# A change to a kernel

A Trainium2 kernel in raw Bass. Each change is traced through the code before it is run; then its result is given, and at the end why.

## The inputs

From the reference program:

~~~python
kernel_name = 'mk_conv_seq_d4_conv_nchw96_r2_73770f'
~~~

The reference program's inputs, by name, type and shape:

~~~text
x: float32 [8, 48, 64, 64]
L0_conv_r_m: float32 []
L0_conv_wh_m: float32 [48, 5]
L0_conv_ww_m: float32 [48, 5]
L0_conv_r_l: float32 []
L0_conv_wh_l: float32 [48, 5]
L0_conv_ww_l: float32 [48, 5]
L0_conv_w_fuse: float32 [48, 48]
L0_conv_bnf_g: float32 [48]
L0_conv_bnf_b: float32 [48]
L0_conv_bnf_m: float32 [48]
L0_conv_bnf_v: float32 [48]
L0_conv_dg_wh: float32 [48, 3]
L0_conv_dg_ww: float32 [48, 3]
L0_conv_dg_g: float32 [48]
L0_conv_dg_b: float32 [48]
L0_conv_dg_m: float32 [48]
L0_conv_dg_v: float32 [48]
L0_conv_act_a: float32 [48]
L0_conv_ca_w1: float32 [8, 48]
L0_conv_ca_g: float32 [8]
L0_conv_ca_b: float32 [8]
L0_conv_ca_m: float32 [8]
L0_conv_ca_v: float32 [8]
L0_conv_ca_a: float32 [8]
L0_conv_ca_wh: float32 [48, 8]
L0_conv_ca_ww: float32 [48, 8]
L1_conv_w_f: float32 [192, 96, 3, 3]
L1_conv_b_f: float32 [192]
L1_conv_w_b: float32 [192, 96, 3, 3]
L1_conv_b_b: float32 [192]
L1_conv_w_proj: float32 [48, 96]
L1_conv_gamma: float32 [48]
L1_conv_beta: float32 [48]
L2_conv_w_f: float32 [192, 96, 3, 3]
L2_conv_b_f: float32 [192]
L2_conv_w_b: float32 [192, 96, 3, 3]
L2_conv_b_b: float32 [192]
L2_conv_w_proj: float32 [48, 96]
L2_conv_gamma: float32 [48]
L2_conv_beta: float32 [48]
L3_conv_w1: float32 [288, 48]
L3_conv_g1: float32 [288]
L3_conv_b1: float32 [288]
L3_conv_m1: float32 [288]
L3_conv_v1: float32 [288]
L3_conv_wd: float32 [288, 1, 3, 3]
L3_conv_gd: float32 [288]
L3_conv_bd: float32 [288]
L3_conv_md: float32 [288]
L3_conv_vd: float32 [288]
L3_conv_w2: float32 [48, 288]
L3_conv_g2: float32 [48]
L3_conv_b2: float32 [48]
L3_conv_m2: float32 [48]
L3_conv_v2: float32 [48]
~~~

## The kernel

This version passes the check below. Parts that the changes do not touch are left out, as marked.

~~~python
import concourse.bass as bass
from concourse import mybir
from contextlib import ExitStack
import numpy as np
F32 = mybir.dt.float32
F32R = mybir.dt.float32r
I32 = mybir.dt.int32
ALU = mybir.AluOpType
ACT = mybir.ActivationFunctionType
AX = mybir.AxisListType
B, C, H, W = 8, 48, 64, 64
P = 128
HALF = 64
HB = B // 2
PAIRS = C // 2
BW = B * W
WP = W + 2
# ... lines 18 to 39 left out
def peeled(eng, count, body):
    body(0)
    with eng.Fori(1, count) as k:
        body(k)
def axial_filters(nc, D, hs):
    ctx = ExitStack()
    NS = 4
    with ctx:
# ... lines 48 to 51 left out
        def sem(name):
            sems.append(nc.alloc_semaphore(name))
            return sems[-1]
# ... lines 55 to 66 left out
        xc = sb("xc", [P, NS, 2, HB, H])
# ... lines 68 to 86 left out
        with nc.Block() as block:
            @block.sync
            def _(sp):
                sp.dma_start(taps[:, :], D["tap_table"]).then_inc(loaded, 16)
                sp.dma_start(tapc[:, :], D["tap_consts"]).then_inc(loaded, 16)
                def load(pair, s):
                    sp.dma_start(xr[:, s, :], D["x_rows"][pair]).then_inc(x_in[s], 16)
                    sp.dma_start(xc[:, s], D["x_cols"][pair].rearrange("p (a b y) -> p a b y", a=2, b=HB)
                                 ).then_inc(x_in[s], 16)
                def step(k, last=False):
                    for s in range(NS):
# ... lines 98 to 106 left out
                        for q, name in enumerate(("mixed", "edged")):
# ... lines 108 to 110 left out
                with sp.Fori(0, PAIRS // NS - 1) as k:
# ... lines 112 to 137 left out
            def _(dve):
# ... lines 139 to 145 left out
                nc.vector.tensor_tensor(shift[:, :], radius[:, :], tapc[:, 0:1], ALU.mult).then_inc(hat_steps, 1)
                dve.wait_ge(hat_steps, 5)
                nc.vector.tensor_scalar(dist[:, 1, :], dist[:, 0, :], shift[:, 0:1], None, ALU.subtract).then_inc(hat_steps, 1)
                dve.wait_ge(hat_steps, 6)
                nc.vector.tensor_scalar(dist[:, 0, :], dist[:, 1, :], -1.0, 1.0, ALU.mult, ALU.add).then_inc(hat_steps, 1)
                nc.vector.tensor_scalar(dist[:, 2, :], dist[:, 1, :], 1.0, None, ALU.add).then_inc(hat_steps, 1)
                dve.wait_ge(hat_steps, 8)
                nc.vector.tensor_tensor(dist[:, 1, :], dist[:, 0, :], dist[:, 2, :], ALU.min).then_inc(hat_steps, 1)
                dve.wait_ge(hat_steps, 9)
                nc.vector.tensor_scalar(hat[:, :], dist[:, 1, :], 0.0, None, ALU.max).then_inc(hat_ready, 1)
                for n in range(1, NG, 2):
                    dve.wait_ge(built, n + 1)
                    g = groups[n]
                    nc.vector.tensor_copy(filt[:, :, g[0]:g[0] + len(g)],
                                          ps[n % BANKS][:, 0:COLS * len(g)].rearrange("p (i c) -> p c i", c=COLS)
                                          ).then_inc(kept_d, 1)
                dve.wait_ge(kept_a, n_act)
                dve.wait_ge(kept_d, n_dve)
                def copy_pair(pair, s):
                    for q in range(2):
                        for h in range(2):
                            lo = h * HALF
                            nc.vector.tensor_copy(fy[lo:lo + HALF, s, q, lo:lo + HALF].unsqueeze(1),
                                                  filt[lo:lo + HALF, bass.ds(pair + q * PAIRS, 1), :])
                            last = nc.vector.tensor_copy(fx[lo:lo + HALF, s, :, q, lo:lo + HALF],
                                                         filt[q * HALF:(q + 1) * HALF, bass.ds(2 * pair + YCOLS, 2), :])
                    last.then_inc(pair_copied, 1)
                def step(k, last=False):
                    for s in range(NS):
                        dve.wait_ge(filtered, 2 * NS * k + 2 * s + 2)
                        wait(dve, stored[s], 32 * k)
                        nc.vector.tensor_copy(stage[:, s, :, 1, :], ps[2 * s + 1][:, :].rearrange("p (q n) -> p q n", q=2)
                                              ).then_inc(staged_d, 1)
                        if not last:
                            copy_pair(NS * k + (s + NS), s)
                for s in range(NS):
                    copy_pair(s, s)
                step(0)
                with dve.Fori(1, PAIRS // NS - 1) as k:
                    step(k)
                step(PAIRS // NS - 1, last=True)
            @block.tensor
            def _(pe):
                pe.wait_ge(loaded, 32)
                pe.wait_ge(hat_ready, 1)
                for n, g in enumerate(groups):
                    if n >= BANKS:
                        m = n - BANKS
                        pe.wait_ge(kept_d if m % 2 else kept_a, m // 2 + 1)
                    for r, i in enumerate(g):
                        for h in range(2):
                            rows = slice(32 * h, 32 * h + 32)
                            mm = nc.tensor.matmul(ps[n % BANKS][h * HALF:(h + 1) * HALF, r * COLS:(r + 1) * COLS],
                                                  hat[rows, H - 1 - i:2 * H - 1 - i], taps[rows, :], start=(r == 0), stop=True,
                                                  skip_group_check=True)
                    mm.then_inc(built, 1)
                pe.wait_ge(kept_a, n_act)
                pe.wait_ge(kept_d, n_dve)
                def step(k):
                    for s in range(NS):
                        wait(pe, x_in[s], 32 * k + 32)
                        wait(pe, pair_copied, NS * k + s + 1)
                        for i in range(2):
                            bank = ps[2 * s + i]
                            wait(pe, staged_d if i else staged_a, NS * k + s - (NS - 1))
                            for q in range(2):
                                nc.tensor.matmul(bank[:, q * BW // 2:(q + 1) * BW // 2], fy[:, s, q, :],
                                                 xr[:, s, i * BW // 2:(i + 1) * BW // 2],
                                                 start=(q == 0), stop=False, skip_group_check=True)
                            for b in range(HB // 2):
                                for h in range(2):
                                    out = bank[h * HALF:(h + 1) * HALF, :].rearrange("p (q b n) -> p q b n", q=2, n=P)
                                    mm = nc.tensor.matmul(out[:, :, b, :], xc[:, s, h, i * HB // 2 + b, :],
                                                          fx[:, s, h, :, :].rearrange("p q n -> p (q n)"),
                                                          start=False, stop=True, skip_group_check=True)
                            mm.then_inc(filtered, 1)
                peeled(pe, PAIRS // NS, step)
def mix_and_attend(nc, D, hs, out_rows):
    ctx = ExitStack()
    K = HALF + C
    UNIT = 4
    UNITS = H // UNIT
# ... lines 228 to 233 stand in the diff
        def sb(name, shape, dt=F32):
            return ctx.enter_context(nc.sbuf_tensor(name, shape, dt))
        def sem(name):
            sems.append(nc.alloc_semaphore(name))
            return sems[-1]
        kept = hs[:, 0:H // 2, :].rearrange("p a n -> p (a n)").rearrange("p (u n) -> p u n", n=UC)
        mixed = sb("mixed_sb", [P, NL, UC])
        edged = sb("edged_sb", [P, NL, UC])
        scaled = sb("scaled", [P, 2, UC])
        total = sb("total", [P, 2, UC])
        wf = sb("wf", [P, P])
        par = sb("par", [P, 9])
        half_power = sb("half_power", [P, 2])
        var = sb("var", [P, 2])
        rs = sb("rs", [P, 2])
        scale = sb("scale", [P, 2])
        shift = sb("shift_bn", [P, 4])
        slope = sb("slope", [P, 1])
        means = sb("means", [P, H * HB])
        w1 = sb("ca_w1", [P, P])
        wg = sb("ca_wg", [P, 2, HALF])
        cpar = sb("ca_par", [P, 5])
        tmp = sb("ca_tmp", [P, 4])
        cs = sb("ca_cs", [P, 3])
        ps = [ctx.enter_context(nc.psum_tensor(f"mxps{i}", [P, BW], F32)) for i in range(4)]
        ps_mean = ctx.enter_context(nc.psum_tensor("ps_mean", [P, BW], F32))
        ps_gate = ctx.enter_context(nc.psum_tensor("ps_gate", [P, BW], F32))
        z = mixed[:, 0:2, :].rearrange("p a n -> p (a n)").rearrange("p (a n) -> p a n", n=BW)
        gate = mixed[:, 2, 0:BW].rearrange("p (a n) -> p a n", a=2)
        loaded = sem("m_loaded")
        steps = sem("m_steps")
        consts = sem("m_consts")
        x_in = [sem(f"m_x_in{s}") for s in range(NL)]
        zero_m, zero_e = sem("m_zero_mixed"), sem("m_zero_edged")
        multiplied = sem("m_multiplied")
        affine = sem("m_affine")
        added = sem("m_added")
        negs = sem("m_negs")
        done = sem("m_done")
        summed = sem("m_summed")
        columns = sem("m_columns")
        squeezed = sem("c_squeezed")
        normed = sem("c_normed")
        zneg = sem("c_zneg")
        zdone = sem("c_zdone")
        widened = sem("c_widened")
# ... lines 280 to 285 stand in the diff
                body(u, u)
            with eng.Fori(1, UNITS // NL) as k:
                for s in range(NL):
                    body(k * NL + s, s)
        with nc.Block() as block:
            @block.sync
            def _(sp):
                for tile, name in ((wf, "w_fuse_T"), (par, "mix_params"), (w1, "ca_w1_T"), (cpar, "ca_params")):
                    sp.dma_start(tile[:, :], D[name]).then_inc(loaded, 16)
                sp.dma_start(wg[:, :, :], D["ca_wg_T"]).then_inc(loaded, 16)
                def load(u, s):
                    u = held(sp, u)
                    if isinstance(u, int) and u < NL:
                        sp.wait_ge(zero_m, u + 1)
                        sp.wait_ge(zero_e, u + 1)
                    else:
                        sp.wait_ge(added, held(sp, u - (NL - 1)))
                    for q, tile in (("mixed_c", mixed), ("edged_c", edged)):
                        for h in range(2):
                            sp.dma_start(tile[h * HALF:h * HALF + C, s, :].rearrange("p (y n) -> p y n", y=UNIT),
# ... lines 306 to 312 stand in the diff
                sp.wait_ge(stored, 32 * UNITS)
            @block.gpsimd
            def _(pool):
                for s in range(NL):
                    pool.memset(edged[:, s, :], 0.0).then_inc(zero_e, 1)
                pool.memset(half_power[:, :], -0.5).then_inc(steps, 1)
                pool.wait_ge(loaded, 80)
                pool.tensor_scalar(var[:, :], par[:, 3:8:4], EPS, 0.0, ALU.add, ALU.add).then_inc(steps, 1)
                pool.wait_ge(steps, 2)
                pool.tensor_tensor(rs[:, :], var[:, :], half_power[:, :], ALU.pow).then_inc(steps, 1)
                pool.wait_ge(steps, 3)
                pool.tensor_tensor(scale[:, :], rs[:, :], par[:, 0:5:4], ALU.mult).then_inc(steps, 1)
                pool.wait_ge(steps, 4)
                pool.tensor_tensor(shift[:, 0:2], par[:, 2:7:4], scale[:, :], ALU.mult).then_inc(steps, 1)
                pool.wait_ge(steps, 5)
                pool.tensor_tensor(shift[:, 2:4], par[:, 1:6:4], shift[:, 0:2], ALU.subtract).then_inc(steps, 1)
                pool.wait_ge(steps, 6)
                pool.tensor_tensor(shift[:, 0:1], shift[:, 2:3], shift[:, 3:4], ALU.add).then_inc(consts, 1)
                pool.tensor_scalar(slope[:, :], par[:, 8:9], -1.0, 1.0, ALU.mult, ALU.add).then_inc(consts, 1)
                pool.tensor_scalar(tmp[:, 0:1], cpar[:, 3:4], EPS, 0.0, ALU.add, ALU.add).then_inc(steps, 1)
                pool.wait_ge(steps, 7)
                pool.tensor_tensor(tmp[:, 1:2], tmp[:, 0:1], half_power[:, 0:1], ALU.pow).then_inc(steps, 1)
                pool.wait_ge(steps, 8)
                pool.tensor_tensor(tmp[:, 2:3], tmp[:, 1:2], cpar[:, 0:1], ALU.mult).then_inc(steps, 1)
                pool.wait_ge(steps, 9)
                pool.tensor_tensor(tmp[:, 3:4], cpar[:, 2:3], tmp[:, 2:3], ALU.mult).then_inc(steps, 1)
                pool.tensor_scalar(cs[:, 0:1], tmp[:, 2:3], 1.0 / W, 0.0, ALU.mult, ALU.add).then_inc(consts, 1)
# ... lines 340 to 345 stand in the diff
                def fuse(u, s, k):
                    pe.wait_ge(x_in[s], 64 * k + 64)
                    wait(pe, affine, 2 * u - 2)
                    for j in range(2):
                        nc.tensor.matmul(ps[2 * (s % 2) + j][:, :], wf[0:K, :], mixed[0:K, s, j * BW:(j + 1) * BW],
                                         start=True, stop=True).then_inc(multiplied, 1)
                def add_columns(u, first=False):
                    pe.wait_ge(done, u + 1)
                    for j in range(UNIT):
                        mm = nc.tensor.matmul(ps_mean[:, ROW:2 * ROW], w1[0:K, :],
                                              kept[0:K, bass.ds(u, 1), j * ROW:(j + 1) * ROW].rearrange("p a n -> p (a n)"),
                                              start=(first and j == 0), stop=True, skip_group_check=True)
                    mm.then_inc(columns, 1)
                for u in range(NL):
                    fuse(u, u, 0)
                    if u >= 2:
                        add_columns(u - 2, first=(u == 2))
                with pe.Fori(1, UNITS // NL) as k:
                    for s in range(NL):
                        fuse(k * NL + s, s, k)
                        add_columns(k * NL + (s - 2))
                for u in range(UNITS - 2, UNITS):
                    add_columns(u)
                pe.wait_ge(summed, UNITS)
                nc.tensor.matmul(ps_mean[:, 0:ROW], w1[0:K, :], means[0:K, :], start=False, stop=True,
                                 skip_group_check=True).then_inc(squeezed, 1)
                pe.wait_ge(zdone, 1)
                for a in range(2):
                    for h in range(2):
                        lo = h * HALF
                        mm = nc.tensor.matmul(ps_gate[lo:lo + HALF, a * ROW:(a + 1) * ROW],
                                              wg[lo:lo + HALF, a, :], z[lo:lo + HALF, 2, a * ROW:(a + 1) * ROW],
                                              start=(a == 0), stop=True, skip_group_check=True)
                mm.then_inc(widened, 1)
            @block.scalar
            def _(act):
                act.wait_ge(consts, 5)
                def step(u, s):
                    t = s % 2
                    wait(act, done, u - 1)
                    for j in range(2):
                        act.wait_ge(multiplied, 2 * u + (j + 1))
                        nc.scalar.activation(scaled[:, t, j * BW:(j + 1) * BW], ps[2 * t + j][:, :], ACT.Identity,
                                             bias=shift[:, 0:1], scale=scale[:, 0:1]).then_inc(affine, 1)
                    act.wait_ge(added, u + 1)
                    nc.scalar.activation(scaled[:, t, :], total[:, t, :], ACT.Relu, scale=-1.0).then_inc(negs, 1)
                unit_loop(act, step)
                act.wait_ge(squeezed, 1)
                nc.scalar.activation(z[:, 0, :], ps_mean[:, :], ACT.Identity, bias=cs[:, 1:2], scale=cs[:, 0:1]).then_inc(normed, 1)
                act.wait_ge(widened, 1)
                nc.scalar.activation(gate, ps_gate[:, :].rearrange("p (a n) -> p a n", a=2), ACT.Sigmoid).then_inc(gated, 1)
            @block.vector
            def _(dve):
                for s in range(NL):
                    nc.vector.memset(mixed[:, s, :], 0.0).then_inc(zero_m, 1)
                dve.wait_ge(consts, 2)
                x_sums = means[:, :].rearrange("p (u n) -> p u n", u=UNITS)
                def add_rows(u):
                    dve.wait_ge(done, u + 1)
                    nc.vector.tensor_reduce(x_sums[:, bass.ds(u, 1), :].rearrange("p a n -> p (a n)"),
                                            kept[:, bass.ds(u, 1), :].rearrange("p a (n w) -> p (a n) w", w=W),
                                            AX.X, ALU.add).then_inc(summed, 1)
                def step(u, s, k):
                    t = s % 2
                    dve.wait_ge(affine, 2 * u + 2)
                    dve.wait_ge(x_in[s], 64 * k + 64)
                    nc.vector.scalar_tensor_tensor(total[:, t, :], edged[:, s, :], scale[:, 1:2], scaled[:, t, :],
                                                   ALU.mult, ALU.add).then_inc(added, 1)
                    if not (isinstance(u, int) and u == 0):
                        add_rows(u - 1)
                    dve.wait_ge(negs, u + 1)
                    nc.vector.scalar_tensor_tensor(kept[:, bass.ds(u, 1), :].rearrange("p a n -> p (a n)"), scaled[:, t, :],
                                                   slope[:, 0:1], total[:, t, :], ALU.mult, ALU.add).then_inc(done, 1)
                for u in range(NL):
                    step(u, u, 0)
                with dve.Fori(1, UNITS // NL) as k:
                    for s in range(NL):
                        step(k * NL + s, s, k)
                add_rows(UNITS - 1)
                dve.wait_ge(normed, 1)
                nc.vector.tensor_scalar(z[:, 1, :], z[:, 0, :], 0.0, cs[:, 2:3], ALU.min, ALU.mult).then_inc(zneg, 1)
                dve.wait_ge(zneg, 1)
# ... lines 428 to 447 stand in the diff
    K = HALF + C
    GAP = HALF - C
    FLAT = B * WP
    LEAD = 2
    PART = HB * W
    parts = [slice(j * PART, (j + 1) * PART) for j in range(2)]
    with ctx:
        sems = []
        ctx.callback(release, nc, sems)
        def sb(name, shape, dt=F32):
            return ctx.enter_context(nc.sbuf_tensor(name + tag, shape, dt))
        def sem(name):
            sems.append(nc.alloc_semaphore(name + tag))
            return sems[-1]
        NCH = 7
        NW = 2 * NCH * 2 * K
        WROWS = -(-NW // BW)
        raw = hs[:, H // 2:H // 2 + WROWS, :].rearrange("p a n -> p (a n)")[:, 0:NW]
        w = sb("w", [P, 2, NCH, 2, K], F32R)
        mask = sb("mask", [P, 2, 2])
        xf = sb("xf", [P, 2, BW])
        xs = sb("xs", [P, 2, FLAT + 2 * LEAD], F32R)
        xh = sb("xh", [P, 2, 2, 2, FLAT], F32R)
        xc = sb("xc", [P, 2, 2, FLAT], F32R)
        gate_if = sb("gate_if", [P, 2, BW])
        gate_o = sb("gate_o", [P, 2, BW])
        keep = sb("keep", [P, BW])
        begun = sb("begun", [P, 13])
        cell = ctx.enter_context(nc.psum_tensor("cell" + tag, [P, BW], F32))
        tanh_c = ctx.enter_context(nc.psum_tensor("tanh_c" + tag, [P, 2, BW], F32))
        ps = [[ctx.enter_context(nc.psum_tensor(f"gates{d}{m}" + tag, [P, BW], F32)) for m in range(2)] for d in range(2)]
        w_loaded = sem("w_loaded")
        w_hi = sem("w_hi")
        w_ready = sem("w_ready")
        cleared = sem("cleared")
        xf_cleared = sem("xf_cleared")
        x_in = [sem(f"x_in{s}") for s in range(2)]
        x_hi = sem("x_hi")
        x_lo = [sem(f"x_lo{d}") for d in range(2)]
        x_spread = [[sem(f"x_spread{d}{s}") for s in range(2)] for d in range(2)]
        gates = [[sem(f"gates_if{d}"), sem(f"gates_go{d}")] for d in range(2)]
        sig_if = [sem(f"sig_if{d}") for d in range(2)]
        tanh_g = [sem(f"tanh_g{d}") for d in range(2)]
        sig_o = [sem(f"sig_o{d}") for d in range(2)]
        tanhs = [sem(f"tanhs{d}") for d in range(2)]
        kept = [sem(f"kept{d}") for d in range(2)]
        added = [sem(f"added{d}") for d in range(2)]
        cells = [sem(f"cells{d}") for d in range(2)]
        h_hi = [[sem(f"h_hi{d}_half{j}") for j in range(2)] for d in range(2)]
        h_copy = [sem(f"h_copy{d}") for d in range(2)]
        h_full = [sem(f"h_full{d}") for d in range(2)]
        h_lo = [sem(f"h_lo{d}") for d in range(2)]
        LO, HI = 0, 1
        SPREAD = 64
        def padded(ap):
            return ap.rearrange("p (b w) -> p b w", b=B)
        def inner(ap):
            return padded(ap)[:, :, 1:W + 1]
        def wide(ap):
            return ap.rearrange("p (b w) -> p b w", b=B)
        ACT_HALF, DVE_HALF = 1, 0
        def half(ap, j):
            return padded(ap)[:, j * HB:(j + 1) * HB, 1:W + 1]
        def x_rows(r, rows):
            return xs[rows, r, LEAD:LEAD + FLAT]
        with nc.Block() as block:
            @block.sync
            def _(sp):
                sp.dma_start(raw, D[weights]).then_inc(w_loaded, 16)
                sp.dma_start(mask[:, :, :], D["l_mask"]).then_inc(w_loaded, 16)
                def load(row_f, row_b, r):
                    sp.dma_start(xf[far[0]:far[0] + C, r, :], rows_in[row_f]).then_inc(x_in[r], 16)
                    sp.dma_start(xf[far[1]:far[1] + C, r, :], rows_in[row_b]).then_inc(x_in[r], 16)
                def spread(d, s):
                    for a in range(2):
                        some = x_rows(s, slice(far[d] + a * GAP, far[d] + (a + 1) * GAP)).bitcast(F32)
                        sp.dma_start(xh[a * HALF + C:(a + 1) * HALF, d, s, :, :].bitcast(F32), some.unsqueeze(1).broadcast_to([GAP, 2, FLAT])
                                     ).then_inc(x_spread[d][s], 16)
                    rest = xs[far[d] + 2 * GAP:far[d] + C, s, LEAD - 1:LEAD - 1 + FLAT].bitcast(F32)
                    shifts = bass.AP(rest.tensor, rest.offset, [list(rest.ap[0]), [1, 3], [1, FLAT]])
# ... lines 528 to 553 left out
                with sp.Fori(0, H // 2 - 2) as k:
# ... lines 555 to 557 left out
            def _(pool):
                pool.memset(xs[:, :, :].bitcast(F32), 0.0).then_inc(cleared, 1)
                def state_lo(t, row, d, s):
# ... lines 561 to 563 left out
                    whole = hs[n:n + C, bass.ds(row, 1), :].rearrange("p a (b w) -> p (a b) w", b=B)
# ... lines 565 to 585 left out
                with pool.Fori(0, H // 2 - 1) as k:
# ... lines 587 to 589 left out
            def _(pe):
                pe.wait_ge(w_ready, 4)
                pe.wait_ge(cleared, 3)
                with pe.Fori(0, H // 2) as k:
                    for s in range(2):
                        for d in range(2):
                            def chunk(m, q, tile, lo, first=False, last=False):
                                return nc.tensor.matmul(ps[d][m][0:K, :], w[:, d, q, m, :], padded(tile)[:, :, lo:lo + W],
# ... lines 598 to 617 left out
            def _(act):
# ... lines 619 to 622 left out
                def state(row, d):
                    return hs[near[d]:near[d] + C, bass.ds(row, 1), :].rearrange("p a n -> p (a n)")
                def state_hi(t, row, d, s):
                    n = near[d]
                    act.wait_ge(h_full[d], t * 2 + 2)
                    nc.scalar.activation(half(xh[n:n + C, d, s, HI, :], ACT_HALF), state(row, d)[:, parts[ACT_HALF]].rearrange("p (b w) -> p b w", b=HB),
# ... lines 629 to 632 left out
                def step(k, first=False, last=False):
                    for s in range(2):
                        for d in range(2):
# ... lines 636 to 652 left out
                            for j, part in enumerate(parts):
# ... lines 654 to 656 left out
                with act.Fori(1, H // 2 - 1) as k:
# ... lines 658 to 660 left out
            def _(dve):
# ... lines 662 to 682 left out
                for d in range(2):
                    dve.wait_ge(w_hi, d + 1)
                    for q, chunks in enumerate((slice(0, 1), slice(1, 4))):
                        part = w[:, d, chunks].rearrange("p a b c -> p (a b c)")
                        whole = raw[:, d * per_d + chunks.start * 2 * K:d * per_d + chunks.stop * 2 * K]
                        nc.vector.scalar_tensor_tensor(part, part.bitcast(F32), mask[:, d, q:q + 1], whole, ALU.mult, ALU.add
                                                       ).then_inc(w_ready, 1)
                dve.wait_ge(cleared, 3)
                for d in range(2):
                    for i, first in enumerate((*h_hi[d], h_lo[d], h_copy[d], sig_if[d], sig_o[d])):
                        nc.vector.memset(begun[:, 6 * d + i:6 * d + i + 1], 0.0).then_inc(first, 1)
                def step(k, more=2, last=False):
                    for s in range(2):
                        for d in range(2):
# ... lines 697 to 699 left out
                            nc.vector.tensor_tensor(keep[n:n + C, :], gate_if[f:f + C, d, :], cell[f:f + C, :],
                                                    ALU.mult).then_inc(kept[d], 1)
                            dve.wait_ge(tanh_g[d], 2 * k + (s + 1))
                            nc.vector.tensor_tensor(ps[d][1][n:n + C, :], gate_if[n:n + C, d, :], ps[d][1][n:n + C, :],
                                                    ALU.mult).then_inc(added[d], 1)
                            dve.wait_ge(kept[d], 2 * k + (s + 1))
# ... lines 706 to 712 left out
                            whole = hs[n:n + C, bass.ds(row, 1), :].rearrange("p a n -> p (a n)")
                            for j, part in enumerate(parts):
                                dve.wait_ge(tanhs[d], 4 * k + (2 * s + j + 1))
                                nc.vector.tensor_tensor(whole[:, part], gate_o[f:f + C, d, part], tanh_c[f:f + C, j, 0:PART],
                                                        ALU.mult).then_inc(h_full[d], 1)
                            if not (last and s == 1):
                                dve.wait_ge(h_full[d], 4 * k + (2 * s + DVE_HALF + 1))
                                nc.vector.memset(begun[:, 12:13], 0.0)
                                nc.vector.tensor_copy(half(xh[n:n + C, d, 1 - s, HI, :], DVE_HALF), whole[:, parts[DVE_HALF]].rearrange("p (b w) -> p b w", b=HB)
                                                      ).then_inc(h_hi[d][DVE_HALF], 1)
                split_hi(2, 0)
                with dve.Fori(0, H // 2 - 2) as k:
# ... lines 725 to 727 left out
class ResidualConstants:
# ... lines 729 to 774 left out
    def load(self, sp, D):
        for tile, name in ((self.bn1, "b_bn1"), (self.bn2, "b_bn2"), (self.bnh, "b_bn_hid"), (self.bnd, "b_bn_dep"),
                           (self.wd, "b_wd"), (self.eye, "b_eye"), (self.bnr, "b_bn_rows"), (self.bno, "b_bn_out"),
                           (self.w1, "b_w1_T"), (self.w2, "b_w2_T")):
            sp.dma_start(tile[tuple(slice(None) for _ in tile.shape)], D[name]).then_inc(self.loaded, 16)
    def spread(self, sp):
# ... lines 781 to 785 left out
        sp.dma_start(self.wide1[:, :], self.row1.unsqueeze(0).broadcast_to([HALF + C, HID])).then_inc(self.rows_in, 16)
        sp.dma_start(self.wide2[:, :], self.row2.unsqueeze(0).broadcast_to([P, HALF])).then_inc(self.rows_in, 16)
    def prepare(self, pool):
        steps, made = self.steps, self.made
        def scale_of(tmp, variance, gain, n):
# ... lines 791 to 794 left out
            return pool.tensor_tensor(tmp[:, 2, :], tmp[:, 1, :], gain, ALU.mult).then_inc(steps, 1)
        def bias_of(dst, bn, tmp, n):
            pool.wait_ge(steps, n)
            pool.tensor_tensor(tmp[:, 3, :], bn[:, 2, :], tmp[:, 2, :], ALU.mult).then_inc(steps, 1)
# ... lines 799 to 809 left out
        pool.tensor_tensor(self.wds[:, :, :], self.wd[:, :, :], self.td[:, 2, :].unsqueeze(2).broadcast_to([P, SETS_H, 9]),
                           ALU.mult).then_inc(steps, 1)
        bias_of(self.bias_d[:, :], self.bnd, self.td, 15)
        for g in range(SETS_H):
            pool.tensor_tensor(self.diag[:, g, :, :], self.eye[:, :].unsqueeze(1).broadcast_to([P, 9, self.Q]),
                               self.wds[:, g, :].unsqueeze(2).broadcast_to([P, 9, self.Q]), ALU.mult).then_inc(made, 1)
# ... lines 816 to 820 left out
        pool.tensor_tensor(self.w1s[:, :], self.w1[:, :], self.wide1[:, :], ALU.mult).then_inc(made, 1)
        n2 = self.BLK * self.SETS + QUARTERS
        pool.tensor_tensor(self.w2s[:, :, :], self.w2[:, :, :], self.wide2[:, :].unsqueeze(1).broadcast_to([P, n2, HALF]),
                           ALU.mult).then_inc(made, 1)
        pool.wait_ge(made, 9)
def project_and_norm(nc, D, hs, rows_in, rows_out, weights, params, tag, residual=None):
# ... lines 827 to 829 left out
    UNIT = 4
    with ctx:
# ... lines 832 to 835 left out
        def sem(name):
            sems.append(nc.alloc_semaphore(name + tag))
            return sems[-1]
# ... lines 839 to 852 left out
        kept = sem("y_kept")
# ... lines 854 to 864 left out
        with nc.Block() as block:
            @block.sync
            def _(sp):
# ... lines 868 to 872 left out
                for y in range(0, HH, UNIT):
                    sp.wait_ge(projected, y + UNIT)
                    for h in range(2):
                        sp.dma_start(hs[h * HALF:h * HALF + C, HH + y:HH + y + UNIT, :],
                                     rows_in[h * HH + y:h * HH + y + UNIT].rearrange("y c n -> c y n")).then_inc(r_in, 16)
                if residual:
                    residual.spread(sp)
                for y in range(0, HH, UNIT):
                    sp.wait_ge(valued, y + UNIT)
                    for h in range(2):
                        sp.dma_start(rows_out[h * HH + y:h * HH + y + UNIT].rearrange("y c n -> c y n"),
                                     hs[h * HALF:h * HALF + C, y:y + UNIT, :]).then_inc(stored, 16)
                sp.wait_ge(stored, 32 * (HH // UNIT))
            @block.gpsimd
            def _(pool):
# ... lines 888 to 894 left out
                pool.tensor_tensor(cs[:, 0:1], tmp[:, 1:2], par[:, 0:1], ALU.mult).then_inc(steps, 1)
                pool.wait_ge(steps, 4)
                pool.tensor_tensor(tmp[:, 2:3], tot[:, 0:1], cs[:, 0:1], ALU.mult).then_inc(steps, 1)
# ... lines 898 to 900 left out
            def _(pe):
                pe.wait_ge(loaded, 48)
                for y in range(HH):
                    if y >= NB:
                        pe.wait_ge(kept, y - NB + 1)
# ... lines 906 to 915 left out
            def _(act):
                for y in range(HH):
                    act.wait_ge(projected, y + 1)
                    nc.scalar.activation(hs[:, y, :], ps[y % NB][:, :], ACT.Copy).then_inc(kept, 1)
                act.wait_ge(consts, 1)
                def step(y):
                    row = hs[0:K, bass.ds(y, 1), :].rearrange("p a n -> p (a n)")
                    nc.scalar.activation(row, row, ACT.Relu, bias=cs[0:K, 1:2], scale=cs[0:K, 0:1]).then_inc(normed, 1)
                with act.Fori(0, HH) as y:
                    step(y)
            @block.vector
            def _(dve):
                for y in range(HH):
                    dve.wait_ge(kept, y + 1)
# ... lines 930 to 935 left out
                nc.vector.scalar_tensor_tensor(tmp[:, 3:4], tot[:, 2:3], tot[:, 2:3], tot[:, 1:2], ALU.mult, ALU.add).then_inc(steps, 1)
                dve.wait_ge(steps, 1)
                nc.vector.tensor_scalar(tmp[:, 0:1], tmp[:, 3:4], EPS, None, ALU.add).then_inc(steps, 1)
                dve.wait_ge(r_in, 32 * (HH // UNIT))
                def step(y):
                    row, x = (hs[0:K, bass.ds(y + n, 1), :].rearrange("p a n -> p (a n)") for n in (0, HH))
                    dve.wait_ge(normed, y + 1)
                    nc.vector.tensor_tensor(row, row, x, ALU.add).then_inc(valued, 1)
                with dve.Fori(0, HH) as y:
                    step(y)
def inverted_residual(nc, D, rows_in, out, made):
# ... lines 947 to 964 left out
    NUMBER = {e: i for i, e in enumerate(EXPANDS)}
    ORDER = [(dy, dx) for dy in (0, -1, 1) for dx in range(3)]
    INNER = [tap for tap in ORDER if tap != (0, 1)]
    with ctx:
# ... lines 969 to 972 left out
        def sem(name):
            sems.append(nc.alloc_semaphore(name))
            return sems[-1]
# ... lines 976 to 980 left out
        acc_v = [sb(f"b_acc_v{i}", [P, BLK * B, W]) for i in range(2)]
        h2 = sb("b_h2", [P, 2, BLK, BW])
        h2_r = sb("b_h2_r", [P, 2 * LEAD, BLK, QB * W])
# ... lines 984 to 1019 left out
        def targets(k, n):
            if n < EPB - 1:
                g, p = divmod(n, 2)
                return [(hid[g][:, (BLK * k + 2 * p + h) % RING, :, 1:W + 1], g) for h in range(2)]
            first = BLK * k + 1
            return [(hid_r[:, first + h:first + h + 3:2, :, 1:W + 1], 2) for h in range(2)]
        def view(bank, n):
            if n < EPB - 1:
                return bank[:, :].rearrange("p (b w) -> p b w", w=W)
            return bank[:, 0:2 * QB * W].rearrange("p (r b w) -> p r b w", r=2, w=W)
        with nc.Block() as block:
# ... lines 1031 to 1054 left out
            def _(pe):
                def expand(k, n):
# ... lines 1057 to 1070 left out
                    else:
                        for q in range(QUARTERS):
                            for h in range(2):
                                rows = slice(h * HALF, h * HALF + C)
                                mm = nc.tensor.matmul(banks(e)[h][q * Q:(q + 1) * Q, 0:2 * QB * W], w1s[rows, SETS * P:HID],
                                                      xs[rows, s, :, q * QB * W:(q + 1) * QB * W], start=True, stop=True,
                                                      skip_group_check=True)
                    mm.then_inc(expanded, 1)
                def depthwise(k, g):
# ... lines 1080 to 1086 left out
                    if g == SETS:
                        for n, (dy, dx) in enumerate(ORDER):
                            for i in range(BLK):
                                for j in range(BLK):
                                    r = (j - i) % BLK
                                    y = BLK * (k + r) + 1 + dy
                                    mm = nc.tensor.matmul(dw[r][j * Q:(j + 1) * Q, :], diag[i * Q:(i + 1) * Q, g, 3 * dy + 3 + dx, :],
                                                          hid_r[i * Q:(i + 1) * Q, y:y + BLK, :, dx:dx + W].rearrange("p r b w -> p (r b) w"),
# ... lines 1095 to 1097 left out
                    for n, (dy, dx) in enumerate(ORDER):
                        for i in range(BLK):
                            for j in range(BLK):
# ... lines 1101 to 1105 left out
                                mm = nc.tensor.matmul(dw[r][j * Q:(j + 1) * Q, :], diag[i * Q:(i + 1) * Q, g, 3 * dy + 3 + dx, :],
                                                      hid[g][i * Q:(i + 1) * Q, y % RING, :, dx:dx + W],
# ... lines 1108 to 1120 left out
                def reduce_rest(k, p):
                    first = k - k % LEAD
                    pe.wait_ge(squashed_a, BLK * (sets_before(first, SETS) + 1))
                    for q in range(QUARTERS):
                        for h in range(2):
                            mm = nc.tensor.matmul(ys[p][h * HALF:(h + 1) * HALF, q * QB * W:(q + 1) * QB * W],
# ... lines 1127 to 1162 left out
            def _(act):
# ... lines 1164 to 1178 left out
                def begin_v(k):
# ... lines 1180 to 1184 left out
                    src = hid[1][:, BLK * k % RING:BLK * k % RING + BLK, :, 1:1 + W].rearrange("p r b w -> p (r b) w")
# ... lines 1186 to 1217 left out
            def _(dve):
# ... lines 1219 to 1221 left out
                for g in range(SETS):
                    for side in (0, W + 1):
                        nc.vector.memset(hid[g][:, :, :, side:side + 1], 0.0).then_inc(pads, 1)
                for side in (0, W + 1):
                    nc.vector.memset(hid_r[:, :, :, side:side + 1], 0.0).then_inc(pads, 1)
                for y in (0, H + 1):
                    nc.vector.memset(hid_r[:, y, :, 1:W + 1], 0.0).then_inc(pads, 1)
# ... lines 1229 to 1237 left out
                def taps_set(k, some):
                    for n in some:
# ... lines 1240 to 1247 left out
                        for at, slot, rows in pieces(k, dy):
                            src = hid[1][:, slot:slot + rows, :, dx:dx + W].rearrange("p r b w -> p (r b) w")
                            part = acc_v[k % 2][:, at * B:(at + rows) * B, :]
                            nxt = nc.vector.scalar_tensor_tensor(part, src, wds[:, 1, 3 * dy + 3 + dx:3 * dy + 4 + dx], part, ALU.mult, ALU.add)
# ... lines 1252 to 1271 left out
def build(nc, D, out):
    ctx = ExitStack()
    with ctx:
        made = ResidualConstants(nc, ctx)
        hs_ctx = ctx.enter_context(ExitStack())
        hs = hs_ctx.enter_context(nc.sbuf_tensor("hs", [P, H, BW], F32))
        mixed = nc.dram_tensor("mixed", (PAIRS, P, BW), F32, kind="Internal").ap()
# ... lines 1279 to 1282 left out
        rows = [nc.dram_tensor(f"rows{i}", (H, C, BW), F32, kind="Internal").ap() for i in range(3)]
        axial_filters(nc, D, hs)
        mix_and_attend(nc, D, hs, rows[0].rearrange("(u y) c (h n) -> u c y h n", y=4, h=2))
        for n, layer in enumerate(("l1", "l2")):
# ... lines 1287 to 1291 left out
def halves(rows, n=HALF):
    rows = np.asarray(rows)
# ... lines 1294 to 1297 left out
def layout(inputs):
# ... lines 1299 to 1302 left out
    A["x_rows"] = x.reshape(B, PAIRS, 2, H, W).transpose(1, 2, 3, 0, 4).reshape(PAIRS, P, BW)
    A["x_cols"] = x.reshape(HB, 2, PAIRS, 2, H, W).transpose(2, 1, 5, 3, 0, 4).reshape(PAIRS, P, 2 * HB * H)
# ... lines 1305 to 1308 left out
        rows = table[32 * h:32 * h + TAPS]
        rows[0:5, ay] = L["wh_m"][h::2].T
        rows[5:10, ay] = L["wh_l"][h::2].T
        rows[10, ay] = 2.0
        rows[10, ey] = 1.0
# ... lines 1314 to 1341 left out
    for layer in ("l1", "l2"):
# ... lines 1343 to 1346 left out
        for d, (wd, bd, near, far) in enumerate(((Q["w_f"], Q["b_f"], 0, HALF), (Q["w_b"], Q["b_b"], HALF, 0))):
            mid = wd[:, :, 1, :].reshape(4, C, 2 * C, 3)
            for m, (a, b) in enumerate(((0, 1), (2, 3))):
                for gate, col in ((a, near), (b, far)):
                    cols = slice(col, col + C)
                    x_w, h_w = mid[gate, :, :C], mid[gate, :, C:]
# ... lines 1353 to 1361 left out
                    w[6 * gap:6 * gap + 2, d, 0, m, cols] = bd.reshape(4, C)[gate]
# ... lines 1363 to 1410 left out
def kernel(**inputs):
# ... lines 1412 to 1416 left out
    out = nc.dram_tensor("out_rows", (H, C, B, W), F32, kind="ExternalOutput").ap()
# ... lines 1418 to 1420 left out
~~~

## The check

Each version is built for the chip and then run in the instruction-level simulator with its race detector on. The run must end, and the outputs must be finite and agree with the reference within bounds. A version can fail by a data race, a semaphore race, a deadlock, NaN or inf, wrong values, a read of memory that it has not written, or a refusal by the build. The simulator fills memory that was never written with NaN and refuses most reads of bytes that still belong to an earlier tile.

## Change 1, to the kernel above

~~~diff
--- before.py
+++ after.py
@@ -228,6 +228,8 @@
     ROW = HB * W
     UC = UNIT * ROW
     NL = 4
+    POOL_UNITS = tuple(range(2, UNITS, 3))
+    DVE_UNITS = tuple(u for u in range(UNITS) if u not in POOL_UNITS)
     with ctx:
         sems = []
         ctx.callback(release, nc, sems)
@@ -280,6 +282,8 @@
         gated = sem("c_gated")
         times_w = sem("c_times_w")
         times_h = sem("c_times_h")
+        pool_w = sem("c_pool_w")
+        pool_h = sem("c_pool_h")
         stored = sem("c_stored")
         def unit_loop(eng, body):
             for u in range(NL):
@@ -306,7 +310,10 @@
                                          D[q][:, u, :, h, :]).then_inc(x_in[s], 16)
                 unit_loop(sp, load)
                 for u in range(UNITS):
-                    sp.wait_ge(times_h, u + 1)
+                    if u in POOL_UNITS:
+                        sp.wait_ge(pool_h, POOL_UNITS.index(u) + 1)
+                    else:
+                        sp.wait_ge(times_h, DVE_UNITS.index(u) + 1)
                     for h in range(2):
                         sp.dma_start(out_rows[u, :, :, h, :],
                                      kept[h * HALF:h * HALF + C, u, :].rearrange("p (y n) -> p y n", y=UNIT)).then_inc(stored, 16)
@@ -340,6 +347,16 @@
                 pool.wait_ge(steps, 10)
                 pool.tensor_tensor(cs[:, 1:2], cpar[:, 1:2], tmp[:, 3:4], ALU.subtract).then_inc(consts, 1)
                 pool.tensor_scalar(cs[:, 2:3], cpar[:, 4:5], -1.0, 0.0, ALU.add, ALU.add).then_inc(consts, 1)
+                pool.wait_ge(gated, 1)
+                for n, u in enumerate(POOL_UNITS):
+                    rows = kept[:, u:u + 1, :].rearrange("p a (y n) -> p (a y) n", y=UNIT)
+                    pool.tensor_tensor(rows, rows, gate[:, 1, :].unsqueeze(1).broadcast_to([P, UNIT, ROW]),
+                                       ALU.mult).then_inc(pool_w, 1)
+                    rows = kept[:, u:u + 1, :].rearrange("p a (n w) -> p (a n) w", w=W)
+                    a_h = gate[:, 0, :].rearrange("p (u n) -> p u n", u=UNITS)
+                    pool.wait_ge(pool_w, n + 1)
+                    pool.tensor_tensor(rows, rows, a_h[:, u:u + 1, :].rearrange("p a n -> p (a n)").unsqueeze(2)
+                                       .broadcast_to([P, UNIT * HB, W]), ALU.mult).then_inc(pool_h, 1)
             @block.tensor
             def _(pe):
                 pe.wait_ge(loaded, 80)
@@ -428,20 +445,20 @@
                 nc.vector.tensor_tensor(z[:, 2, :], z[:, 0, :], z[:, 1, :], ALU.add).then_inc(zdone, 1)
                 dve.wait_ge(gated, 1)
                 def by_column(u):
-                    rows = kept[:, bass.ds(u, 1), :].rearrange("p a (y n) -> p (a y) n", y=UNIT)
+                    rows = kept[:, u:u + 1, :].rearrange("p a (y n) -> p (a y) n", y=UNIT)
                     nc.vector.tensor_tensor(rows, rows, gate[:, 1, :].unsqueeze(1).broadcast_to([P, UNIT, ROW]),
                                             ALU.mult).then_inc(times_w, 1)
-                def by_row(u):
-                    rows = kept[:, bass.ds(u, 1), :].rearrange("p a (n w) -> p (a n) w", w=W)
+                def by_row(n, u):
+                    rows = kept[:, u:u + 1, :].rearrange("p a (n w) -> p (a n) w", w=W)
                     a_h = gate[:, 0, :].rearrange("p (u n) -> p u n", u=UNITS)
-                    dve.wait_ge(times_w, u + 1)
-                    nc.vector.tensor_tensor(rows, rows, a_h[:, bass.ds(u, 1), :].rearrange("p a n -> p (a n)").unsqueeze(2)
+                    dve.wait_ge(times_w, n + 1)
+                    nc.vector.tensor_tensor(rows, rows, a_h[:, u:u + 1, :].rearrange("p a n -> p (a n)").unsqueeze(2)
                                             .broadcast_to([P, UNIT * HB, W]), ALU.mult).then_inc(times_h, 1)
-                by_column(0)
-                with dve.Fori(1, UNITS) as u:
-                    by_column(u)
-                    by_row(u - 1)
-                by_row(UNITS - 1)
+                by_column(DVE_UNITS[0])
+                for n, u in enumerate(DVE_UNITS):
+                    if n + 1 < len(DVE_UNITS):
+                        by_column(DVE_UNITS[n + 1])
+                    by_row(n, u)
 def lstm_scans(nc, D, hs, rows_in, weights, tag):
     ctx = ExitStack()
     near, far = (0, HALF), (HALF, 0)
~~~

### Trace

1. Hunks in order.
 - Constants: `POOL_UNITS` and `DVE_UNITS` are added from `UNITS`.
 - Semaphores: `pool_w` and `pool_h` are added.
 - Sync: the store loop waits on `pool_h` or `times_h` by unit.
 - GpSimd: after the constants it waits for `gated`, then does the two gate multiplies on `kept` for its own units.
 - Vector: `by_column` and `by_row` lose the hardware loop, take static slices, and cover `DVE_UNITS` only. `by_row` waits by position `n`.

2. Numbers. H = 64 and UNIT = 4 give UNITS = 16. HB = 4 and W = 64 give ROW = 256, UC = 1024, BW = 512. `range(2, 16, 3)` gives POOL_UNITS = (2, 5, 8, 11, 14), five units. DVE_UNITS is (0, 1, 3, 4, 6, 7, 9, 10, 12, 13, 15), eleven units. The two tuples are disjoint and together hold 16 units. `UNITS` is bound before both lines, so the names resolve.

3. Is each unit multiplied exactly once by each gate? `kept` is `hs[:, 0:32, :]`, which is 32*512 = 16384 elements per partition, or 16 units of 1024. Each unit belongs to one tuple, and each engine runs both the column and the row multiply for its units. Pool and Vector write different 1024-element ranges, so their writes never overlap.

4. Shapes of the new Pool operands. Column multiply: `kept[:, u:u + 1, :]` is [128, 1, 1024]; with y=4 it becomes [128, 4, 256]. `gate[:, 1, :]` is [128, 256], broadcast to [128, 4, 256]. Row multiply: with w=64 the rows become [128, 16, 64]. `gate[:, 0, :]` with u=16 is [128, 16, 16]; one unit is [128, 16], and unsqueezed it broadcasts to [128, UNIT * HB, W] = [128, 16, 64]. These agree, also for u = 14, whose slice 14:15 lies inside 16.

5. Legality on GpSimd. All operands are SBUF: `kept` is part of `hs`, and `gate` is `mixed[:, 2, 0:BW]`. PSUM is not touched; the sigmoid moves `ps_gate` to SBUF on Scalar first. Both kinds of step-0 broadcast stand elsewhere as Pool inputs: `self.diag` is made with `unsqueeze(1)` and `unsqueeze(2)` broadcasts under `ALU.mult`. The output equals the first input element for element, so no shifted overlap exists. The dtype is F32 throughout.

6. Does Pool read `gate` after it is written? `pool.wait_ge(gated, 1)` precedes all of it, and the only printed increment of `gated` is on the sigmoid that writes `gate`. The increment is attached to that producing instruction, so it marks completion.

7. Could Pool overwrite `kept` while an earlier reader or writer still uses it? Pool waits on nothing but `gated`, so the chain must carry it.
 - Vector's last write of each unit increments `done`; PE's `add_columns(u)` waits `done >= u + 1`, up to 16 at u = 15.
 - Vector's `add_rows` reads `kept` and increments `summed`; PE waits `summed >= UNITS`, 16.
 - PE's own reads in `add_columns` precede the `squeezed` matmul on the PE queue. The Trainium skill states that matmuls start and complete in program order, so `squeezed` comes after those reads.
 - Scalar waits `squeezed`, then increments `normed`; Vector makes `zdone`; PE waits `zdone`, increments `widened`; Scalar waits `widened`, increments `gated`.
 Every earlier access of units 2, 5, 8, 11, 14 is therefore before `gated`.

8. Pool's own read-after-write. Unit 2 (n = 0): the column multiply increments `pool_w` to 1, then `pool.wait_ge(pool_w, 1)` stands before the row multiply on the same bytes. Unit 8 (n = 2): waits 3. Unit 14 (n = 4): waits 5. At the moment of each wait exactly n + 1 increments have been issued, so only the intended ones can satisfy it. The Trainium skill warns that consecutive Pool instructions are not a barrier between Q7 cores; the wait closes that, and the next unit's column multiply touches other bytes.

9. Vector's order. `by_column(0)` comes first. Trip n = 0: `by_column(1)`, then `by_row(0, 0)` waits `times_w >= 1`. Trip n = 2, u = 3: `by_column(4)` is the fourth column multiply, and the wait is 3; column unit 3 was the third. Trip n = 10, u = 15: the guard skips the column multiply and the wait is 11, the total. Can a later column multiply satisfy an earlier wait? Vector is strict FIFO with one datapath, so the (n+1)th increment comes from the (n+1)th column multiply, and the later one is behind it. The index is positional, not the unit number, so a wait such as `times_w >= 16` never appears.

10. Sync. u = 0 waits `times_h >= 1`, u = 1 waits 2, u = 2 waits `pool_h >= 1`, u = 3 waits `times_h >= 3`. u = 8 waits `pool_h >= 3`; u = 14 waits `pool_h >= 5`; u = 15 waits `times_h >= 11`. Each matches the position of that unit's row multiply: `DVE_UNITS.index(3)` is 2, and `by_row(2, 3)` is the third increment. Pool increments `pool_h` in tuple order; could its row multiplies finish out of order? Before unit n's row multiply is issued, `pool_w >= n + 1` needs the column multiply that was issued after the previous row multiply, and each Q7 core takes its shares in turn. A core's column share thus follows its share of the previous row multiply, so the counts arrive in order.

11. Deadlock. Pool and Vector wait for nothing from each other here, and Sync waits only on their counters. The loads on Sync are all issued before the store loop. `gated` needs Scalar, PE and Vector, none of which waits on Pool beyond `consts`, which Pool finishes before `gated`. `stored` ends at 16 units * 2 * 16 = 512 = `32 * UNITS`.

12. End of block and cleanup. The new semaphores go through `sem`, so they enter the list that `release` handles; that function is not printed. The final values are all observed: `pool_w` 5 by Pool, `pool_h` 5 by Sync, `times_w` 11 by Vector, `times_h` 11 by Sync. A second waiter on `gated` adds no increment. Two more semaphores leave the printed set of this phase at about thirty, under the 256 on the core, of which some are reserved.

13. Vector and Pool run together with two SBUF inputs each. They share a port pair; that is a lock that costs time, and both release it after each instruction. All their starts are partition 0, so the different-quadrant hang does not apply.

14. Finite values. Partitions 48 to 63 of each half belong to both paths as before: `kept` is written over all 128 partitions and the gate matmuls cover both 64-row halves. Pool multiplies the same fp32 operands in the same column-then-row order, so the values carry over.

15. Weighing. No fault follows from the printed lines. The riskiest new access is Pool's in-place write of `kept[:, u:u + 1, :]`, ordered against the earlier readers by `pool.wait_ge(gated, 1)` through `squeezed` and `widened`, with `pool.wait_ge(pool_w, n + 1)` closing its own chain. The forecast is a pass.

Verdict before the run: it passes the check (chance of passing: 93 in 100).

### Result

The version passed the check.

## Why change 1 passed

A near version deadlocked:

~~~text
DeadlockException: Deadlock detected!
simulate(): machine quiescent with 41 timeline(s) still parked — deadlock:
  core 0 I-1084: parked on SemWait { wait: SyncWait { sync_type: semaphore, id: 121, ant_name: Some("c_gated"), wait_mode: sem_ge_imm, wait_value: Some(1), wait_reg: None }, receive_overhead_ns: 35 }
  core 0 I-1121: parked on SemWait { wait: SyncWait { sync_type: semaphore, id: 110, ant_name: Some("m_affine"), wait_mode: sem_ge_imm, wait_value: Some(2), wait_reg: None }, receive_overhead_ns: 29 }
[cut]
~~~

From that version to this one:

~~~diff
--- before.py
+++ after.py
@@ -337,14 +337,4 @@
                 pool.tensor_tensor(shift[:, 0:1], shift[:, 2:3], shift[:, 3:4], ALU.add).then_inc(consts, 1)
                 pool.tensor_scalar(slope[:, :], par[:, 8:9], -1.0, 1.0, ALU.mult, ALU.add).then_inc(consts, 1)
-                pool.wait_ge(gated, 1)
-                for n, u in enumerate(POOL_UNITS):
-                    rows = kept[:, u:u + 1, :].rearrange("p a (y n) -> p (a y) n", y=UNIT)
-                    pool.tensor_tensor(rows, rows, gate[:, 1, :].unsqueeze(1).broadcast_to([P, UNIT, ROW]),
-                                       ALU.mult).then_inc(pool_w, 1)
-                    rows = kept[:, u:u + 1, :].rearrange("p a (n w) -> p (a n) w", w=W)
-                    a_h = gate[:, 0, :].rearrange("p (u n) -> p u n", u=UNITS)
-                    pool.wait_ge(pool_w, n + 1)
-                    pool.tensor_tensor(rows, rows, a_h[:, u:u + 1, :].rearrange("p a n -> p (a n)").unsqueeze(2)
-                                       .broadcast_to([P, UNIT * HB, W]), ALU.mult).then_inc(pool_h, 1)
                 pool.tensor_scalar(tmp[:, 0:1], cpar[:, 3:4], EPS, 0.0, ALU.add, ALU.add).then_inc(steps, 1)
                 pool.wait_ge(steps, 7)
@@ -358,4 +348,14 @@
                 pool.tensor_tensor(cs[:, 1:2], cpar[:, 1:2], tmp[:, 3:4], ALU.subtract).then_inc(consts, 1)
                 pool.tensor_scalar(cs[:, 2:3], cpar[:, 4:5], -1.0, 0.0, ALU.add, ALU.add).then_inc(consts, 1)
+                pool.wait_ge(gated, 1)
+                for n, u in enumerate(POOL_UNITS):
+                    rows = kept[:, u:u + 1, :].rearrange("p a (y n) -> p (a y) n", y=UNIT)
+                    pool.tensor_tensor(rows, rows, gate[:, 1, :].unsqueeze(1).broadcast_to([P, UNIT, ROW]),
+                                       ALU.mult).then_inc(pool_w, 1)
+                    rows = kept[:, u:u + 1, :].rearrange("p a (n w) -> p (a n) w", w=W)
+                    a_h = gate[:, 0, :].rearrange("p (u n) -> p u n", u=UNITS)
+                    pool.wait_ge(pool_w, n + 1)
+                    pool.tensor_tensor(rows, rows, a_h[:, u:u + 1, :].rearrange("p a n -> p (a n)").unsqueeze(2)
+                                       .broadcast_to([P, UNIT * HB, W]), ALU.mult).then_inc(pool_h, 1)
             @block.tensor
             def _(pe):
~~~

The place most open to breaking is where Pool's `pool.wait_ge(gated, 1)` stands. Pool's queue is strict FIFO by the Trainium skill, so that wait holds back everything Pool has after it. `gated` comes only from Scalar's sigmoid, and Scalar begins with `act.wait_ge(consts, 5)`. Pool supplies all five `consts`: `shift[:, 0:1]`, `slope`, `cs[:, 0:1]`, `cs[:, 1:2]`, `cs[:, 2:3]`. In this version the wait follows the `cs[:, 2:3]` line with its `.then_inc(consts, 1)`, so all five are issued before Pool stops.

The near version put the wait right after `slope`. `consts` then stays at 2, Scalar never starts, `gated` never rises and Pool never reaches the `cs` lines. The message fits: I-1084 is parked on `c_gated` at 1, and I-1121 on `m_affine` at 2, a count only Scalar's first activations give. The message names no engine; Vector's own wait on `gated` stands behind its `affine` waits, which never pass here, so I-1084 is Pool's wait; I-1121 is likely Vector's `dve.wait_ge(affine, 2 * u + 2)` at u = 0 or PE's `2 * u - 2` at u = 2.

The rule, from the code: a wait must not precede, on its own queue, an increment its release depends on. For the data, `gated` follows every earlier reader of `kept` through `summed`, `squeezed` and `widened`, and `pool.wait_ge(pool_w, n + 1)` orders Pool's second multiply.

The trace in hindsight. Step 11 decided it: Scalar, PE and Vector wait on Pool only for `consts`, "which Pool finishes before `gated`". It leaves out that `gated` also needs Sync's loads, which wait for Pool's `zero_e`; those memsets stand first on Pool's queue in both versions. Recounted, that is five increments above the new wait, against Scalar's need of 5. The closing step, though, named the `kept` overwrite as riskiest, while the near version broke on the wait's position, which got one clause. The other counts hold: 5 and 11 units, `stored` 512, 27 semaphores in this phase. The pass settles, for the simulator, the operand shapes and the order among Pool, Vector and Sync. Step 12 rested on the unprinted `release`. The port lock of step 13 and the Q7 ordering of steps 8 and 10 were not run on a chip.

To carry over. When work is added to an engine that also produces constants for others, list the increments that stand after each new wait on that queue and check that the wait's own producer needs none of them.
